# Per-subject token projection followed by a grouped top-4 mixture-of-experts feed-forward layer

A Trainium2 kernel in raw Bass, and a series of changes to it. Each change is traced through the code, then its result is given.

The kernel projects 32 tiles of 128 tokens with per-subject weights, routes each token to 4 of 16 experts, and then runs 32 shared-expert tiles followed by 143 routed tiles through one feed-forward pipeline. PE does the transposes (except those of the routed inputs, which DVE does in `turn_x`) and the split-precision matmuls, ACT the SiLU and the PSUM copies, and DVE the routing, the low-part splits and the gating product `mix`. Pool gathers token rows into the eight slots of `tok_ring` and scatter-adds results from the four slots of `y_ring`, while SP moves weights and has `shuffle` spread each pair of gathered tiles into `x_duo` and `w_ring`. Each queue walks the tiles through its own static code and loops, and only counted semaphores such as `gathered`, `shuffled`, `hid_ready`, `y_ready` and `scatter_ok` order one queue against another.

## The inputs

The reference program's inputs, by name, type and shape:

~~~text
x: float32 [64, 64, 512]
itok_B_0_7: int32 [64]
fside_8xS_0: float32 [8, 64]
L0_cond_weights: float32 [8, 64, 64]
L0_ffn_gate_weight: float32 [16, 512]
L0_ffn_expert_bias: float32 [16]
L0_ffn_gate_proj: float32 [16, 256, 512]
L0_ffn_up_proj: float32 [16, 256, 512]
L0_ffn_down_proj: float32 [16, 512, 256]
L0_ffn_shared_gate: float32 [256, 512]
L0_ffn_shared_up: float32 [256, 512]
L0_ffn_shared_down: float32 [512, 256]
~~~

## The kernel

This version passes the check below. Parts that the changes do not touch are left out, as marked.

~~~python
from contextlib import ExitStack
import concourse.bass as bass
from concourse import mybir
F32 = mybir.dt.float32
F32R = mybir.dt.float32r
F16 = mybir.dt.float16
I32 = mybir.dt.int32
U32 = mybir.dt.uint32
ALU = mybir.AluOpType
ACT = mybir.ActivationFunctionType
AX = mybir.AxisListType
P = 128
B, C, H = 64, 64, 512
N = B * C
NT = N // P
E, TOPK = 16, 4
NG, GS, TOPG = 4, 4, 2
SCALING = 2.5
I = 256
HK, IK = H // P, I // P
UP = HK * 2 * I
EW = UP + IK * H
BC = 8
NB = NT // BC
BE = BC * E
SPLITS = 3
NS = 8
NR = (N * TOPK + E * (P - 1)) // P
NRP = NR + NR % 2
RING = 8
YRING = 4
AHEAD = 14
SHUFFLE_AHEAD = 10
EARLY_AHEAD = 6
QUADS = 4
Q = P // QUADS
DUO_TILES = 2
SPREADS = QUADS + 1
WRING = 2 * RING
SP_PACK = 4
SP_BITS = 6
PAD_SETS = 4
PADS = PAD_SETS * P
PIECES = 3
PW = EW // PIECES
LAST_PIECE = (2 * SPLITS - 1) * PIECES - 1
ENTRIES = 2
PAIRS = ENTRIES * TOPK
DUO = 2
ENTRY_RING = 4
X_CHUNK = 4
BIG = 3.0e38
(GROUPS, TOP_EXPERTS, TIES, COUNTS, WEIGHTS, RANKS, TAKE_TURNS, STARTS, KEYS, WORDS, COLUMNS, TABLES, SLOTS,
 TOP_SLOTS, PLACES) = range(15)
ENTRY_STEPS = {14: (0,), 15: (1, 2), 16: (3,), 17: (4, 5), 18: (6,), 19: (7, 8), 20: (9,), 21: (10, 11),
               22: (12,), 23: (13, 14), 24: (15,)}
N_GROUPS = NT // ENTRIES
FILL_IDX = 25
PE_POS = {18: 0, 26: 1}
PE_POS_FFN = {1: 2, 4: 3}
PE_WORDS, READ_WORDS = 12, 13
PE_SP_WORDS, READ_SP_WORDS = 13, 14
SHARED_LOAD = 8
SHARED_HIGH = {16: 0, 19: 1, 22: 2}
PAD_STORES = 10
PAIR_TABLES = 4
HIGHS = {17: (1, 0), 18: (1, 1), 19: (1, 2), 20: (2, 0), 21: (2, 1), 22: (2, 2)}
LOWS = {25: ((1, 0),), 26: ((1, 1), (1, 2)), 27: ((2, 0), (2, 1)), 28: ((2, 2),)}
RAW_LOADS = {14: 1, 15: 2, 28: 3, 30: 4}
X_COPIES = {1: 1, 5: 2, 9: 3, 13: 4, 17: 5, 21: 6, 25: 7}
FIRST_X_COPY = 30
FIRST_H_LOAD = 3
WEIGHTS_STORE = 3
FIRST_GATHER = 23
class Tile:
    def __init__(self, rnd, slot):
        self.rnd, self.slot = rnd, slot
    def __add__(self, d):
        return Tile(self.rnd + (self.slot + d) // RING, (self.slot + d) % RING)
    def done(self, d=0):
        return self.rnd * RING + (self.slot + d)
def tile_at(n):
    return Tile(n // RING, n % RING)
def run_tiles(eng, first, head, rounds, tail, step):
    for n in range(first, first + head):
        step(tile_at(n), n, n - first)
    start = first + head
    unroll = 2
    with eng.bass.Fori(0, rounds // unroll, engines=[eng.engine], hint_back_edge=True) as turn:
        for j in range(unroll * RING):
            step(Tile(turn * unroll + (start + j) // RING, (start + j) % RING), None, j)
    start += RING * rounds
    for n in range(start, start + tail):
        step(tile_at(n), n, n - start)
def build(nc, x, itok, fside, cond_w, gate_w, expert_bias, ffn_w, out):
    x_rows = x.rearrange("b c t -> (b c) t")
    h_rows = nc.dram_tensor("h_rows", [N + PADS, H + E], F32).ap()
    with ExitStack() as ctx:
        def sb(name, shape, dt=F32):
            return ctx.enter_context(nc.sbuf_tensor(name, shape, dt))
        def ps(name):
            return ctx.enter_context(nc.psum_tensor(name, [P, 512], F32))
        def sem(name):
            return ctx.enter_context(nc.semaphore(name))
# ... lines 105 to 118 left out
        itok8 = sb("itok8", [NS, B], I32)
        subj1h = sb("subj1h", [NS, B])
        fside2 = sb("fside2", [NS, 2 * C])
        bias_tok = sb("bias_tok", [P, NT])
        gate_sb = sb("gate_sb", [P, HK * E])
        ebias = sb("ebias", [P, E])
        raw_w = sb("raw_w", [P, 2 * EW])
        split_w = sb("split_w", [P, SPLITS * 2 * EW], F32R)
        cond_sb = sb("cond_sb", [P, NS * C])
        x_ring = sb("x_ring", [P, RING, H])
        cw_ring = sb("cw_ring", [P, RING, P])
        tok_ring = sb("tok_ring", [P, RING, H + E])
        w_ring = sb("w_ring", [P, WRING, E])
        aT = sb("aT", [P, 2, H])
        xT_hi = sb("xT_hi", [P, 2, H], F32R)
        xT_lo = sb("xT_lo", [P, 2, H], F32R)
        silu, hid = aT[:, :, 0:I], aT[:, :, I:2 * I]
        hidT_hi = sb("hidT_hi", [P, 2, I], F32R)
        hidT_lo = sb("hidT_lo", [P, 2, I], F32R)
        y_ring = sb("y_ring", [P, YRING, H])
        x_duo = x_ring[:].rearrange("p (d w) h -> p d (w h)", w=DUO_TILES).rearrange(
            "p d (j w e) -> p d j w e", j=QUADS, w=DUO_TILES)
        zeros = y_ring[:].rearrange("p r h -> p (r h)")[:, 0:H + E]
        scores = sb("scores", [P, NT * E])
        def home(flat, size):
# ... lines 144 to 189 left out
        ROWS = 12
# ... lines 191 to 275 left out
        xposed = sem("xposed")
        shuffled = [sem(f"shuffled{s}") for s in range(RING // DUO_TILES)]
        turned = sem("turned")
        xT_ready = sem("xT_ready")
        gu_done = sem("gu_done")
        silu_ready = sem("silu_ready")
        hid_ready = sem("hid_ready")
        hid_xposed = sem("hid_xposed")
        hidT_ready = sem("hidT_ready")
        down_done = sem("down_done")
        y_ready = sem("y_ready")
        SMALL = 2 * 16
        TURNS = (NR - RING) // (2 * RING) * 2
        FFN = (0, NT + NR - RING * TURNS - 1, TURNS, 1)
        EARLY = (0, NT + 2 * RING, TURNS - 2, NR - RING * TURNS)
        LAST = NT + NR - 1
        def split_slot(raw_piece, split_piece):
            at = split_piece * PW
            return (raw_w[:, bass.ds(raw_piece * PW, PW)], split_w[:, bass.ds(at, PW)],
                    split_w[:, bass.ds(at + EW, PW)])
        def first_piece(turn, j):
            return split_slot(turn % 2 * PIECES + j, turn * 2 * PIECES + j)
        def y_round(t):
            return t.rnd * (RING // YRING) + t.slot // YRING
        def rows(t, ap):
            return ap[bass.ds(t.done() * P, P), 0:H]
        def is_shared(n):
            return n is not None and n < NT
        block = ctx.enter_context(nc.Block())
        @block.sync
        def _(sp):
# ... lines 307 to 312 left out
            def load_x(n):
                t = tile_at(n)
                sp.wait_ge(cond_done, t.done(1 - RING))
                sp.dma_start(x_ring[:, t.slot, :], rows(t, x_rows)).then_inc(x_in[t.slot], 16)
            def load_h(n):
                t = tile_at(n)
                if n < RING:
                    sp.wait_ge(h_stored[t.slot], 16 * (NT // RING))
                    sp.wait_ge(a_xposed, NT - RING + n + 1)
                else:
                    sp.wait_ge(xposed, n - RING + 1)
                sp.dma_start(tok_ring[:, t.slot, 0:H], rows(t, h_rows)).then_inc(h_loaded[t.slot], 16)
            for n in range(NT):
                t = tile_at(n)
                if n + RING < NT:
                    load_x(n + RING)
                if n == SHARED_LOAD:
                    sp.dma_start(raw_w[:, 0:EW], ffn_w[E]).then_inc(shared_loaded, 16)
                sp.wait_ge(h_ready, n + 1)
                sp.dma_start(rows(t, h_rows), tok_ring[:, t.slot, 0:H]).then_inc(h_stored[t.slot], 16)
                if n >= NT - RING + FIRST_H_LOAD:
                    load_h(n - (NT - RING + FIRST_H_LOAD))
            for n in range(RING - FIRST_H_LOAD, RING - 1):
                load_h(n)
            def load_raw(turn, odd):
                expert = sp.value_load(order[0:1, bass.ds(turn, 1)], min_val=0, max_val=E - 1)
                sp.dma_start(raw_w[:, bass.ds(odd * EW, EW)],
                             ffn_w[bass.ds(expert, 1), :, :].rearrange("o p w -> (o p) w")
                             ).then_inc(raw_loaded, 16)
            def shuffle(t, n, w_slot, tiles):
                if n is None or n >= NT + RING:
                    sp.wait_ge(turned, t.done(tiles - NT - RING))
                    sp.sem_inc(sp_clear, 1)
                for k in range(tiles):
                    sp.wait_ge(gathered[t.slot + k], (t.rnd - (NT // RING - 1)) * 16)
                    sp.sem_inc(sp_clear, 1)
                duo = t.slot // DUO_TILES
                for quad in range(QUADS):
                    q = quad * Q
                    x_part = x_duo[q:q + Q, duo, :, 0:tiles, :]
                    sp.dma_start(x_part.rearrange("b j w e -> b (j w) e") if tiles == DUO_TILES else x_part[:, :, 0, :],
                                 tok_ring[:, t.slot:t.slot + tiles, quad * P:(quad + 1) * P]
                                 ).then_inc(shuffled[duo], 16)
                sp.dma_start(w_ring[:, w_slot:w_slot + tiles, :], tok_ring[:, t.slot:t.slot + tiles, H:H + E]
                             ).then_inc(shuffled[duo], 16)
            def shared_step(t, n):
                if n in RAW_LOADS:
                    turn = RAW_LOADS[n]
                    if turn == 1:
                        sp.wait_ge(order_ready, 1)
                    else:
                        sp.wait_ge(low_done, PIECES * (turn - 1))
                        sp.wait_ge(raw_loaded, 16 * (turn - 1))
                    load_raw(turn, turn % 2)
                if n + RING - 1 < NT:
                    load_h(n + RING - 1)
            kept = []
            def routed_step(t, n):
                k = t.slot % SP_PACK
                if k == 0:
                    kept[:] = [sp.value_load(sp_word[0:1, bass.ds(
                        t.rnd * (RING // SP_PACK) + (t.slot // SP_PACK - NT // SP_PACK), 1)])]
                word = (kept[0] >> (SP_BITS * k)) & ((1 << SP_BITS) - 1)
                with sp.If(word):
                    turn = (word >> 1).with_bounds(min_val=0, max_val=E)
                    with sp.If(turn):
                        sp.wait_ge(low_done, (turn + 1) * PIECES)
                        sp.sem_inc(sp_clear, 1)
                        sp.wait_ge(raw_loaded, (turn + 1) * 16)
                        sp.sem_inc(sp_clear, 1)
                        load_raw(turn + 2, turn & 1)
                    with sp.If(word & 1):
                        for d in range(1, YRING):
                            before_t = t + -d
                            sp.wait_ge(scattered[before_t.slot % YRING], (y_round(before_t) + 2) * 16)
                            sp.sem_inc(sp_clear, 1)
                    sp.sem_inc(sp_clear, 1)
                sp.wait_ge(y_ready, t.done(1))
                sp.sem_inc(scatter_ok, 1)
            def step(t, n, j):
                if t.slot % DUO_TILES == 0:
                    if n is None:
                        shuffle(t + SHUFFLE_AHEAD, None, (j + SHUFFLE_AHEAD) % WRING, DUO_TILES)
                    else:
                        spread_from = EARLY_AHEAD if n <= NT else SHUFFLE_AHEAD
                        spread_to = EARLY_AHEAD if n < NT else SHUFFLE_AHEAD
                        for m in range(n + spread_from, n + spread_to + 1, DUO_TILES):
                            if NT <= m <= LAST:
                                shuffle(tile_at(m), m, m % WRING, 1 if m == LAST else DUO_TILES)
                if is_shared(n):
                    shared_step(t, n)
                else:
                    if n == NT:
                        sp.wait_ge(sp_words_ready, 1)
                    routed_step(t, n)
            run_tiles(sp, *EARLY, step)
        @block.gpsimd
        def _(pool):
            count = [0]
            def link(ins):
                count[0] += 1
                ins.then_inc(pool_step, 1)
                pool.wait_ge(pool_step, count[0])
# ... lines 416 to 418 left out
            def iota(out_ap, pattern, base, per_partition):
                link(pool.iota(out_ap, pattern, base=base, channel_multiplier=per_partition,
                               allow_small_or_imprecise_dtypes=True))
            iota(part_no[:], [[0, 1]], 0, 1)
            pool.sem_inc(consts, 1)
# ... lines 424 to 437 left out
            def clear_pads():
                for k in range(2):
                    pads = slice(N + k * (PADS // 2), N + (k + 1) * (PADS // 2))
                    pool.dma_start(h_rows[pads, :].rearrange("(s p) e -> p s e", p=P),
                                   zeros.unsqueeze(1).to_broadcast([P, PAD_SETS // 2, H + E])
                                   ).then_inc(scattered[2 * k], 16)
                    pool.dma_start(out[pads, :].rearrange("(s p) e -> p s e", p=P),
                                   zeros[:, 0:H].unsqueeze(1).to_broadcast([P, PAD_SETS // 2, H])
                                   ).then_inc(scattered[2 * k + 1], 16)
            pool.wait_ge(blank, 4)
            pool.wait_ge(cond_loaded, 2 * 16)
            for n in range(NT):
                for half in range(2):
                    subject = pool.value_load(itok_row[0:1, 2 * n + half:2 * n + half + 1],
                                              min_val=0, max_val=NS - 1)
                    if half == 0 and n >= RING:
                        pool.wait_ge(cond_done, n + 1 - RING)
                    a, b = half * C, half * C + C
                    pool.tensor_copy(cw_ring[a:b, n % RING, a:b],
                                     cond_sb[a:b, bass.ds(subject * C, C)]).then_inc(cond_w_ready, 1)
                if n == PAIR_TABLES:
                    pool.wait_ge(cond_w_ready, 2 * (n + 1))
                    late_consts()
                elif n == PAD_STORES:
                    clear_pads()
            def gather(r):
                if r >= RING:
                    pool.wait_ge(shuffled[r % RING // DUO_TILES], 16 * SPREADS * (r // RING))
                pool.indirect_dma_start(tok_ring[:, r % RING, :], None, h_rows[:, :],
                                        bass.IndirectOffsetOnAxis(idx_all[:, r:r + 1], 0)
                                        ).then_inc(gathered[r % RING], 16)
            def scatter(r):
                pool.indirect_dma_start(out[:, :], bass.IndirectOffsetOnAxis(idx_all[:, r:r + 1], 0),
                                        y_ring[:, r % YRING, :], None, compute_op=ALU.add
                                        ).then_inc(scattered[r % YRING], 16)
            for n in range(NT):
                t = tile_at(n)
                s = t.slot % YRING
                pool.wait_ge(y_ready, n + 1)
                pool.wait_ge(x_copied[n // X_CHUNK], 16)
# ... lines 478 to 481 left out
                                   ).then_inc(weights_stored, 16)
                if n == FIRST_GATHER:
                    pool.wait_ge(weights_stored, 16)
                    pool.wait_ge(slots_ready, 1)
                    for s in range(YRING):
                        pool.wait_ge(scattered[s], 16)
                    for s in range(RING):
                        pool.wait_ge(h_stored[s], 16 * (NT // RING))
                if FIRST_GATHER <= n < FIRST_GATHER + RING:
                    r = n - FIRST_GATHER
                    pool.wait_ge(xposed, NT - RING + r + 1)
                    gather(r)
            for r in range(RING, AHEAD):
                gather(r)
            for s in range(YRING):
                pool.wait_ge(scattered[s], 16 * (NT // YRING + 1))
            for r in range(NR):
                if r + AHEAD < NR:
                    gather(r + AHEAD)
                pool.wait_ge(scatter_ok, r + 1)
                scatter(r)
            for s in range(YRING):
                pool.wait_ge(scattered[s], 16 * ((NT + NR + YRING - 1 - s) // YRING + 1))
        @block.scalar
        def _(act):
            for n in range(RING):
                if n == 2:
                    act.wait_ge(cond_loaded, 2 * 16)
                act.dma_start(x_ring[:, n, :], rows(tile_at(n), x_rows)).then_inc(x_in[n], 16)
            act.wait_ge(blank, 2)
            act.activation(warm[:], ones[:, 0:1], ACT.Sigmoid)
            def copy_x(k):
                chunk = slice(k * X_CHUNK * P, (k + 1) * X_CHUNK * P)
                act.dma_start(out[chunk, :], x_rows[chunk, :]).then_inc(x_copied[k], 16)
            act.wait_ge(bias_ready, 2)
            def split_high(turn, j):
                raw, high, low = first_piece(turn, j)
                act.activation(high, raw, ACT.Copy).then_inc(high_ready, 1)
            for n in range(NT + 2):
                t = tile_at(n)
                if n < NT:
                    act.wait_ge(cond_done, n + 1)
                    if n >= RING:
                        act.wait_ge(h_stored[t.slot], t.rnd * 16)
                        act.wait_ge(a_xposed, n + 1 - RING)
                    act.activation(tok_ring[:, t.slot, 0:H], psY[n % 2][:], ACT.Identity,
                                   bias=bias_tok[:, n:n + 1]).then_inc(h_ready, 1)
                if 1 <= n <= NT:
# ... lines 530 to 544 left out
            def copy_xT(t, n):
                if is_shared(n):
                    act.wait_ge(xposed, t.done(1))
                else:
                    act.wait_ge(turned, t.done(1 - NT))
                if n is None or n >= 2:
                    act.wait_ge(gu_done, t.done(-1))
                act.activation(xT_hi[:, t.slot % 2, :], psT[t.slot % 2][:], ACT.Copy).then_inc(xhi_ready, 1)
            def copy_hidT(t, n):
                act.wait_ge(hid_xposed, t.done(1))
                if n is None or n >= 2:
                    act.wait_ge(down_done, t.done(-1))
                act.activation(hidT_hi[:, t.slot % 2, :], psH[:, 0:I], ACT.Copy).then_inc(hidhi_ready, 1)
# ... lines 558 to 565 left out
            def next_weights(t, word):
                turn = (word >> 8) & 31
                raw_piece, split_piece = word & 7, (word >> 3) & 31
                def piece(k):
                    raw, high, low = split_slot((raw_piece + k).with_bounds(min_val=0, max_val=2 * PIECES - 1),
                                                (split_piece + k).with_bounds(min_val=0, max_val=LAST_PIECE))
                    act.activation(high, raw, ACT.Copy).then_inc(high_ready, 1)
                with act.If(turn):
                    act.wait_ge(raw_loaded, turn * 16)
                    act.sem_inc(act_clear, 1)
                    piece(0)
                    more_pieces = word >> 13
                    with act.If(more_pieces):
                        act.wait_ge(down_done, t.done(-1))
                        piece(1)
                        with act.If(more_pieces >> 1):
                            piece(2)
                            act.sem_inc(act_clear, 1)
                        act.sem_inc(act_clear, 1)
                    act.sem_inc(act_clear, 1)
            def step(t, n, j):
                if n is None or n >= 3:
                    copy_y(t + -3, None if n is None else n - 3)
                if n is None or n < LAST:
                    copy_xT(t + 1, None if n is None else n + 1)
                if n == NT:
                    act.wait_ge(words_ready, 1)
                if not is_shared(n):
                    word = act.value_load(act_word[0:1, bass.ds(t.done(-NT), 1)])
                act.wait_ge(gu_done, t.done(1))
                if n is None or n >= 2:
                    act.wait_ge(hid_ready, t.done(-1))
                act.activation(silu[:, t.slot % 2, :], psGU[t.slot % 2][:, 0:I], ACT.Silu
                               ).then_inc(silu_ready, 1)
                if n != 0:
                    copy_hidT(t + -1, None if n is None else n - 1)
                if not is_shared(n):
                    next_weights(t, word)
                elif n in HIGHS:
                    turn, j = HIGHS[n]
                    if j == 0:
                        act.wait_ge(raw_loaded, 16 * turn)
                    split_high(turn, j)
                if n in X_COPIES:
                    copy_x(X_COPIES[n])
            copy_xT(tile_at(0), 0)
            act.activation(warm[:], ones[:, 0:1], ACT.Silu)
            run_tiles(act, *FFN, step)
            copy_hidT(tile_at(LAST), LAST)
            for n in range(LAST - 2, LAST + 1):
                copy_y(tile_at(n), n)
        @block.tensor
        def _(pe):
            pe.wait_ge(consts, 1)
            def bias():
                pe.wait_ge(subj_ready, 1)
                subj = subj1h[:, :].rearrange("n (c two) -> n two c", two=2)
                for half in range(2):
                    mm = pe.matmul(psH[:, half * NT:(half + 1) * NT], fside2[:], subj[:, half, :],
                                   start=True, stop=True)
                mm.then_inc(bias_ps, 1)
            def transposes(dst, src, parts):
                for k in range(parts):
                    mm = pe.transpose(dst[:, k * P:(k + 1) * P], src[:, k * P:(k + 1) * P], ident[:])
                return mm
            def positions(b):
# ... lines 632 to 634 left out
                if b > 0:
                    pe.wait_ge(pos_read, b)
                pe.matmul(psM[:, 0:BE], before[:], mask[:, b, NG:, :].rearrange("p c e -> p (c e)"), start=True, stop=False)
                mm = pe.matmul(psM[:, 0:BE], ones[:], cum[:, b * BC:(b + 1) * BC, :].rearrange("p c e -> p (c e)"),
                               start=False, stop=True)
                if b == NB - 1:
                    mm = pe.matmul(psM[:, BE:BE + E], ones[:], cum[:, NT, :], start=True, stop=True)
                mm.then_inc(pos_done, 1)
            for n in range(NT + 2):
                t = tile_at(n)
                if n < NT:
                    pe.wait_ge(x_in[t.slot], (t.rnd + 1) * 16)
                    pe.wait_ge(cond_w_ready, 2 * (n + 1))
                    if n >= 2:
                        pe.wait_ge(h_ready, n - 1)
                    pe.matmul(psY[n % 2][:], cw_ring[:, t.slot, :], x_ring[:, t.slot, :],
                              start=True, stop=True).then_inc(cond_done, 1)
                if n == 0:
                    bias()
                elif n == 2:
                    pe.wait_ge(small_loaded, SMALL)
                if 1 <= n <= NT:
                    pe.wait_ge(h_ready, n)
                    if n >= 3:
                        pe.wait_ge(a_xT_ready, n - 2)
                    transposes(psT[(n - 1) % 2], tok_ring[:, (n - 1) % RING, 0:H], HK).then_inc(a_xposed, 1)
                if n >= 2:
                    pe.wait_ge(a_xT_ready, n - 1)
# ... lines 663 to 672 left out
                def sums(at, *terms):
                    for k, (column, rows_e) in enumerate(terms):
                        mm = pe.matmul(psM[0:1, at:at + rows_e.shape[1]], column, rows_e[:, :],
                                       start=(k == 0), stop=(k == len(terms) - 1))
                    return mm
                def col(k):
                    return e_cols[:, k:k + 1]
# ... lines 680 to 684 left out
            def sp_table():
                pe.wait_ge(words_ready, 1)
                pe.wait_ge(order_ready, 1)
                pe.matmul(psM[0:1, 0:NRP], e_cols[:, USED:USED + 1], first[:], start=True, stop=False)
                pe.matmul(psM[0:1, 0:NRP], raw_col[:], prep_ends[:], start=False, stop=True
                          ).then_inc(sp_words_summed, 1)
            def xpose(t, n):
                pe.wait_ge(h_loaded[t.slot], (t.rnd + 1) * 16)
                if n >= 2:
                    pe.wait_ge(xT_ready, t.done(-1))
                transposes(psT[t.slot % 2], tok_ring[:, t.slot, 0:H], HK).then_inc(xposed, 1)
            def xpose_hid(t, n):
                pe.wait_ge(hid_ready, t.done(1))
                if n is None or n >= 1:
                    pe.wait_ge(hidT_ready, t.done())
                transposes(psH, hid[:, t.slot % 2, :], IK).then_inc(hid_xposed, 1)
            def weights(t, n):
                if is_shared(n):
                    return lambda col: split_w[:, col:col + H], None
                word = pe.value_load(pe_word[0:1, bass.ds(t.done(-NT), 1)])
                at = pe.snap((word >> 6).with_bounds(min_val=0, max_val=SPLITS - 1) * (2 * EW))
                return lambda col: split_w[:, bass.ds(at + col, H)], word & 63
            def split_product(dst, high, low, slot, parts, w, col):
                for k in range(parts):
                    c = slice(k * P, (k + 1) * P)
                    for a, at in ((high, 0), (high, EW), (low, 0)):
                        mm = pe.matmul(dst, a[:, slot, c], w(at + col + k * H), start=(k == 0 and a is high and at == 0),
                                       stop=(k == parts - 1 and a is low))
                return mm
            def gate_up(t, n, w, needed):
                if needed is not None:
                    pe.wait_ge(low_done, needed)
                pe.wait_ge(xT_ready, t.done(1))
                if n is None or n >= 2:
                    pe.wait_ge(hid_ready, t.done(-1))
                split_product(psGU[t.slot % 2][:], xT_hi, xT_lo, t.slot % 2, HK, w, 0).then_inc(gu_done, 1)
            def down(t, n, w):
                pe.wait_ge(hidT_ready, t.done(1))
                if n is None or n >= 2:
                    pe.wait_ge(y_ready, t.done(-1))
                split_product(psY[t.slot % 2][:], hidT_hi, hidT_lo, t.slot % 2, IK, w, UP).then_inc(down_done, 1)
# ... lines 726 to 741 left out
            def step(t, n, j):
                if j == 0:
                    kept.clear()
                if n == NT:
                    pe.wait_ge(words_ready, 1)
                at, needed = weights(t, n)
                kept.append(at)
                if n is not None and n + 1 < NT:
                    xpose(t + 1, n + 1)
                gate_up(t, n, kept[-1], needed)
                if n != 0:
                    xpose_hid(t + -1, None if n is None else n - 1)
                if n in PE_POS_FFN:
                    positions(PE_POS_FFN[n])
                elif n == PE_WORDS:
                    word_tables()
                elif n == PE_SP_WORDS:
                    sp_table()
                if is_shared(n):
                    for g in ENTRY_STEPS.get(n - 1, ()):
                        fill_slots(g)
                if n is None or n >= 2:
                    down(t + -2, None if n is None else n - 2,
                         kept[-3] if j >= 2 else weights(t + -2, None if n is None else n - 2)[0])
# ... lines 766 to 771 left out
        def _(v):
            count = [0]
            def put(ins):
                count[0] += 1
                ins.then_inc(dve, 1)
            def settle():
                v.wait_ge(dve, count[0])
            def link(ins):
                put(ins)
                settle()
            def tt(o, a, b, op):
                put(v.tensor_tensor(o, a, b, op))
            def ts(o, a, s1, s2, op0, op1=None):
                if op1 is None:
                    put(v.tensor_scalar(o, a, s1, s2, op0))
                else:
                    put(v.tensor_scalar(o, a, s1, s2, op0, op1))
            def stt(o, a, scalar, b, op0, op1):
                put(v.scalar_tensor_tensor(out=o, in0=a, scalar=scalar, in1=b, op0=op0, op1=op1))
            def per_chunk(ap, n):
                return ap.rearrange("p (c n) -> p c n", n=n)
            def spread(ap, n):
                return ap.unsqueeze(2).to_broadcast([ap.shape[0], ap.shape[1], n])
            def over_chunks(ap, chunks):
                return ap.unsqueeze(1).to_broadcast([ap.shape[0], chunks, ap.shape[1]])
# ... lines 797 to 819 left out
            def batch(table, b):
                return table[:, b * BE:(b + 1) * BE]
# ... lines 822 to 899 left out
            def read_positions(b):
                v.wait_ge(pos_done, b + 1)
                v.tensor_copy(batch(pos, b), psM[:, 0:BE]).then_inc(pos_read, 1)
# ... lines 903 to 908 left out
            def of_e(ap):
                return ap.unsqueeze(2).to_broadcast([P, E, E])
            def of_j(ap):
                return ap.unsqueeze(1).to_broadcast([P, E, E])
# ... lines 913 to 990 left out
            def expert_columns():
                tt(e_prod[:], e_rows[0:E, :, :], ident[0:E, 0:E].unsqueeze(1).to_broadcast([E, ROWS, E]), ALU.mult)
                tt(raw_prod[:], sp_raw[0:E, :], ident[0:E, 0:E], ALU.mult)
                settle()
                put(v.tensor_reduce(e_cols[:], e_prod[:], AX.X, ALU.add))
                put(v.tensor_reduce(raw_col[:], raw_prod[:], AX.X, ALU.add))
                settle()
            def tile_tables():
                tiles = iota_tile[0:E, 0:NR]
                def col(k):
                    return e_cols[:, k:k + 1]
                ts(begun[:], tiles, col(START), col(USED), ALU.is_ge, ALU.mult)
                ts(over[:], tiles, col(END), col(NOT_LAST), ALU.is_ge, ALU.mult)
                ts(first[:], iota_tile[0:E, :], col(START), None, ALU.is_equal)
                ts(from_prep[:], tiles, col(PREP), None, ALU.is_ge)
                ts(prep_ends[:], iota_tile[0:E, :], col(PREP_END), None, ALU.is_equal)
                ts(takes[:], iota_tile[0:E, 0:E + SPLITS + 2], col(TURN), None, ALU.is_equal)
                settle()
                tt(running[:], begun[:], over[:], ALU.subtract)
                stt(preparing[:], tiles, col(PREP_END), from_prep[:], ALU.is_le, ALU.mult)
                settle()
                v.scalar_tensor_tensor(out=piece_no[:], in0=tiles, scalar=col(PREP), in1=preparing[:],
                                       op0=ALU.subtract, op1=ALU.mult).then_inc(tables_ready, 1)
                settle()
            def read_words():
                v.wait_ge(words_summed, 1)
                v.tensor_copy(order[:], psM[0:1, 3 * NR:3 * NR + E + SPLITS + 2]).then_inc(order_ready, 1)
                v.tensor_copy(words[:], psM[0:1, 0:3 * NR]).then_inc(words_ready, 1)
# ... lines 1019 to 1037 left out
            def top_slots():
                for c in range(NT):
                    put(v.max(top8[:, c, :], slot_e[:, c * E:(c + 1) * E]))
                settle()
# ... lines 1042 to 1056 left out
                def duos(ap, n):
                    return ap.rearrange("p (d q) -> p d q", q=DUO).unsqueeze(2).to_broadcast(
                        [P, PAIRS // DUO, n, DUO])
                def every(ap):
                    return ap.unsqueeze(1).to_broadcast([P, PAIRS // DUO, ap.shape[1], DUO])
# ... lines 1062 to 1066 left out
            def split_low(turn, j):
                raw, high, low = first_piece(turn, j)
                v.wait_ge(high_ready, PIECES * turn + j + 1)
                v.tensor_tensor(low, raw, high.bitcast(F32), ALU.subtract).then_inc(low_done, 1)
            def fill_idx():
                v.wait_ge(table_done, N_GROUPS)
                put(v.tensor_copy(table[:], psM[:, 0:NR]))
                settle()
                stt(table_up[:], table[:], 0.0, table[:], ALU.is_gt, ALU.subtract)
                stt(table_pad[:], table[:], 0.0, pad_rows[:, 0:NR], ALU.is_equal, ALU.mult)
                settle()
                ts(table_up[:], table_up[:], -1.0, float(N // 2), ALU.mult, ALU.add)
                settle()
                v.tensor_tensor(idx_all[:], table_up[:], table_pad[:], ALU.add).then_inc(slots_ready, 1)
            def split_x(t):
                v.wait_ge(xhi_ready, t.done(1))
                v.tensor_tensor(xT_lo[:, t.slot % 2, :], psT[t.slot % 2][:], xT_hi[:, t.slot % 2, :].bitcast(F32),
                                ALU.subtract).then_inc(xT_ready, 1)
            def turn_x(t):
                v.wait_ge(xT_ready, t.done(-1))
                v.wait_ge(shuffled[t.slot // DUO_TILES], (t.rnd - (NT // RING - 1)) * 16 * SPREADS)
                v.transpose(psT[t.slot % 2][:].rearrange("p (k b j) -> p k j b", k=HK, j=QUADS),
                            x_duo[:, t.slot // DUO_TILES, :, t.slot % DUO_TILES, :].rearrange(
                                "p j (k a) -> p k j a", k=HK)).then_inc(turned, 1)
            def split_hid(t):
                v.wait_ge(hidhi_ready, t.done(1))
                v.tensor_tensor(hidT_lo[:, t.slot % 2, :], psH[:, 0:I], hidT_hi[:, t.slot % 2, :].bitcast(F32),
                                ALU.subtract).then_inc(hidT_ready, 1)
            def mix(t, n, w_slot, expert):
                v.wait_ge(silu_ready, t.done(1))
                if n is None or n >= 2:
                    v.wait_ge(hid_xposed, t.done(-1))
                half = t.slot % 2
                gate, up = silu[:, half, :], psGU[half][:, I:2 * I]
                if expert is None:
                    ins = v.tensor_tensor(hid[:, half, :], gate, up, ALU.mult)
                else:
                    ins = v.scalar_tensor_tensor(out=hid[:, half, :], in0=gate,
                                                 scalar=w_ring[:, w_slot, bass.ds(expert, 1)],
                                                 in1=up, op0=ALU.mult, op1=ALU.mult)
                ins.then_inc(hid_ready, 1)
            def next_weights(word):
                level = (word >> 12) & 63
                raw_piece, split_piece = (word >> 4) & 7, (word >> 7) & 31
                def piece(k):
                    raw, high, low = split_slot((raw_piece + k).with_bounds(min_val=0, max_val=2 * PIECES - 1),
                                                (split_piece + k).with_bounds(min_val=0, max_val=LAST_PIECE))
                    v.wait_ge(high_ready, level + k)
                    v.sem_inc(dve_clear, 1)
                    v.tensor_tensor(low, raw, high.bitcast(F32), ALU.subtract).then_inc(low_done, 1)
                with v.If(level):
                    piece(0)
                    more_pieces = word >> 18
                    with v.If(more_pieces):
                        piece(1)
                        with v.If(more_pieces >> 1):
                            piece(2)
                            v.sem_inc(dve_clear, 1)
                        v.sem_inc(dve_clear, 1)
                    v.sem_inc(dve_clear, 1)
            def route_part(n):
                if n == READ_WORDS:
                    read_words()
                elif n == READ_SP_WORDS:
                    read_sp_words()
                if n == GROUPS:
                    route_groups(NB - 1)
                elif n == TOP_EXPERTS:
                    top_experts(NB - 1)
                elif n == TIES:
                    chosen_experts(NB - 1)
                elif n == COUNTS:
                    read_positions(NB - 2)
                    count_slots(NB - 1)
                elif n == WEIGHTS:
                    route_weights(NB - 1)
                elif n == RANKS:
                    expert_ranks()
                elif n == TAKE_TURNS:
                    expert_turns()
                elif n == STARTS:
                    expert_starts()
                elif n == KEYS:
                    expert_keys()
                elif n == WORDS:
                    expert_words()
                elif n == COLUMNS:
                    expert_columns()
                elif n == TABLES:
                    tile_tables()
                elif n == SLOTS:
                    token_slots()
                elif n == TOP_SLOTS:
                    top_slots()
                elif n == PLACES:
                    slot_places()
                elif n == FILL_IDX:
                    fill_idx()
                for g in ENTRY_STEPS.get(n, ()):
                    make_entries(g)
                for turn, j in LOWS.get(n, ()):
                    split_low(turn, j)
            def step(t, n, j):
                expert = None
                if n == NT:
                    v.wait_ge(words_ready, 1)
                    v.wait_ge(low_done, PIECES * SPLITS)
                if not is_shared(n):
                    word = v.value_load(dve_word[0:1, bass.ds(t.done(-NT), 1)])
                    expert = word & (E - 1)
                if n is None or n < LAST:
                    split_x(t + 1)
                if n is None or NT - 2 <= n < LAST - 1:
                    turn_x(t + 2)
                if is_shared(n):
                    route_part(n)
                mix(t, n, (j if n is None else n) % WRING, expert)
                if n != 0:
                    split_hid(t + -1)
                if not is_shared(n):
                    next_weights(word)
            route_groups(0)
            top_experts(0)
            chosen_experts(0)
            count_slots(0)
            route_weights(0)
            route_groups(1)
            top_experts(1)
            chosen_experts(1)
# ... lines 1196 to 1205 left out
            route_weights(2)
            split_x(tile_at(0))
            run_tiles(v, *EARLY, step)
            split_hid(tile_at(LAST))
def kernel(x, itok_B_0_7, fside_8xS_0, L0_cond_weights, L0_ffn_gate_weight, L0_ffn_expert_bias,
           L0_ffn_gate_proj, L0_ffn_up_proj, L0_ffn_down_proj, L0_ffn_shared_gate, L0_ffn_shared_up,
           L0_ffn_shared_down):
    import numpy as np
    import concourse.bacc as bacc
    from concourse.bass_utils import run_bass_kernel_spmd as run
    def columns(w):
        e, n, k = w.shape
        return w.transpose(0, 2, 1).reshape(e, k // P, P, n).transpose(0, 2, 1, 3)
    def quad_columns(w):
        e, n, k = w.shape
        return w.transpose(0, 2, 1).reshape(e, QUADS, HK, Q, n).transpose(0, 1, 3, 2, 4).reshape(e, P, HK, n)
    def both(gate, up, order):
        return np.concatenate([order(np.asarray(gate)), order(np.asarray(up))], axis=3).reshape(-1, P, UP)
# ... lines 1224 to 1227 left out
    arrays = {
        "x": np.ascontiguousarray(x),
        "itok": np.ascontiguousarray(itok_B_0_7),
        "fside": np.tile(np.asarray(fside_8xS_0), (1, 2)),
        "cond_w": np.tile(np.asarray(L0_cond_weights).transpose(1, 0, 2).reshape(C, NS * C), (2, 1)),
# ... lines 1233 to 1237 left out
    args = [nc.dram_tensor(n, a.shape, mybir.dt.from_np(a.dtype), kind="ExternalInput").ap()
            for n, a in arrays.items()]
    out = nc.dram_tensor("out", [N + PADS, H], F32, kind="ExternalOutput").ap()
# ... lines 1241 to 1244 left out
~~~

## The check

Each version is built for the chip and then run in the instruction-level simulator with its race detector on. The run must end, and the outputs must be finite and agree with the reference within bounds. A version can fail by a data race (a PSUM bank conflict among them), a semaphore race, a deadlock, NaN or inf, wrong values, a read of memory that it has not written, or a refusal by the build. The simulator fills memory that was never written with NaN and refuses most reads of bytes that still belong to an earlier tile.

## Change 1, to the kernel above

This one passes the check and is taken as given; some later changes start from it.

~~~diff
--- before.py
+++ after.py
@@ -86,7 +86,7 @@
         step(tile_at(n), n, n - first)
     start = first + head
     unroll = 2
-    with eng.bass.Fori(0, rounds // unroll, engines=[eng.engine], hint_back_edge=True) as turn:
+    with eng.Fori(0, rounds // unroll) as turn:
         for j in range(unroll * RING):
             step(Tile(turn * unroll + (start + j) // RING, (start + j) % RING), None, j)
     start += RING * rounds
~~~

## Change 2, to the kernel above

~~~diff
--- before.py
+++ after.py
@@ -497,6 +497,7 @@
                 pool.wait_ge(scattered[s], 16 * (NT // YRING + 1))
             for r in range(NR):
                 if r + AHEAD < NR:
+                    pool.wait_ge(hid_ready, NT + r + AHEAD - RING + 1)
                     gather(r + AHEAD)
                 pool.wait_ge(scatter_ok, r + 1)
                 scatter(r)
~~~

The change adds a wait on `hid_ready` in the Pool queue before each `gather(r + AHEAD)` of the routed loop. Two things are to be checked: whether `mix` can post `NT + r + AHEAD - RING + 1` increments while `scatter(r)` and all later Pool work are unissued, and whether the `shuffled` wait in `gather` still covers every read of the `tok_ring` slot being refilled.

The threshold is 39 + r, posted by `mix` of tile 38 + r. That DVE step first runs `turn_x` of tile 40 + r, whose duo reaches routed tile r + 9 at most; gathers through r + 13 are issued. SP starts that shuffle by its step 32 + r, ahead of that step's `routed_step`. On ACT, `silu` of tile 38 + r follows `copy_y` of tile 35 + r, whose `y_ring` slot, one of four, was last used by tile 31 + r. That is `scatter(r - 1)`, issued one iteration earlier, or a shared tile's for r = 0. Weights come ahead: `RAW_LOADS` covers turns 1 to 4, and `load_raw(turn + 2, turn & 1)` looks two experts on; SP's own `scattered` wait for `scatter(r)` comes at its step 33 + r at the earliest, after that step's `load_raw`. The wait is met without `scatter(r)`; its last value, 167, is below the 175 posts.

`gather(r + AHEAD)` refills the slot of routed tile r + 6, read by the five transfers of `shuffle`; `mix` reads `w_ring` instead. `gather` still waits for `16 * SPREADS * (r // RING)`, 80 for every earlier round. The next round's shuffle cannot add to that count, since it awaits this gather on `gathered`. Every read is covered.

Verdict: it passes the check.

Result: the version passed the check.

## Change 3, on top of change 1

~~~diff
--- before.py
+++ after.py
@@ -491,8 +491,8 @@
                     r = n - FIRST_GATHER
                     pool.wait_ge(xposed, NT - RING + r + 1)
                     gather(r)
-            for r in range(RING, AHEAD):
-                gather(r)
+            pool.wait_ge(hid_ready, NT + 1)
+            gather(RING)
             for s in range(YRING):
                 pool.wait_ge(scattered[s], 16 * (NT // YRING + 1))
             for r in range(NR):
~~~

The change replaces the loop that calls `gather` for `RING` up to `AHEAD` with a wait on `hid_ready` and one call, `gather(RING)`. Two things are to be checked: whether `mix` can bring `hid_ready` to `NT + 1` with only the earlier gathers issued, and whether every tile from `RING` to `NR - 1` is gathered once, so that `gathered` meets the waits in `shuffle`.

Gathers 0 to 7 are issued in Pool's shared loop, at n = 23 to 30. `mix` of tile 32 posts the count `NT + 1` = 33. Its DVE step runs `turn_x` of tile 34 first, which needs gathers 2 and 3 and the shuffle SP starts in step 28. All of that exists, so the `hid_ready` wait passes and `gather(8)` is issued.

The routed loop gathers `r + AHEAD`, from 14 upward. With the loop over `RING` to `AHEAD` gone, tiles 9 to 13 have no gather. In step 32 SP runs `shuffle` for tiles 38, 40 and 42. For the duo at 40, round 5, it waits for `gathered[0]` and `gathered[1]` to reach (5 - 3) * 16 = 32. `gather(8)` lifts the first, but `gathered[1]` holds only the 16 from `gather(1)`.

The next gather into slot 1 is 17, at r = 3. Pool issues 14 at r = 0 and then waits for `scatter_ok` >= 1. SP posts that at the end of `routed_step` for tile 32, which follows the blocked `shuffle`. SP waits for Pool's fourth iteration and Pool waits for SP inside its first: a deadlock.

Verdict: it deadlocks.

Result: the version deadlocked.

~~~text
DeadlockException: Deadlock detected!
simulate(): machine quiescent with 7 timeline(s) still parked — deadlock:
  Core 0: SP waits for PL, PL waits for SP.
  The program has branches, so an instruction said to be still to come may never run.
  Core 0: SP is stuck at I-347 (EventSemaphore, just before kernel.py:353): gathered1 (Sem170) is 16 and must be >= 32. PL I-5258 (DMACopy, kernel.py:466) would add 16, but comes 11 instructions after I-5237, where PL is stuck; 15 more instructions would add to it.
  Core 0: PL is stuck at I-5237 (RegisterMove, just before kernel.py:470): scatter_ok (Sem181) is 0 and must be >= 1. SP I-431 (EventSemaphore) would add 1, but comes 39 instructions after I-347, where SP is stuck; 46 more instructions would add to it.
[cut]
~~~

## Change 4, on top of change 1

~~~diff
--- before.py
+++ after.py
@@ -29,14 +29,11 @@
 NRP = NR + NR % 2
 RING = 8
 YRING = 4
-AHEAD = 14
-SHUFFLE_AHEAD = 10
-EARLY_AHEAD = 6
+AHEAD = 9
+SHUFFLE_AHEAD = 6
 QUADS = 4
 Q = P // QUADS
 DUO_TILES = 2
-SPREADS = QUADS + 1
-WRING = 2 * RING
 SP_PACK = 4
 SP_BITS = 6
 PAD_SETS = 4
@@ -128,7 +125,6 @@
         x_ring = sb("x_ring", [P, RING, H])
         cw_ring = sb("cw_ring", [P, RING, P])
         tok_ring = sb("tok_ring", [P, RING, H + E])
-        w_ring = sb("w_ring", [P, WRING, E])
         aT = sb("aT", [P, 2, H])
         xT_hi = sb("xT_hi", [P, 2, H], F32R)
         xT_lo = sb("xT_lo", [P, 2, H], F32R)
@@ -339,22 +335,19 @@
                 sp.dma_start(raw_w[:, bass.ds(odd * EW, EW)],
                              ffn_w[bass.ds(expert, 1), :, :].rearrange("o p w -> (o p) w")
                              ).then_inc(raw_loaded, 16)
-            def shuffle(t, n, w_slot, tiles):
+            def shuffle(t, n, tiles):
                 if n is None or n >= NT + RING:
                     sp.wait_ge(turned, t.done(tiles - NT - RING))
                     sp.sem_inc(sp_clear, 1)
                 for k in range(tiles):
                     sp.wait_ge(gathered[t.slot + k], (t.rnd - (NT // RING - 1)) * 16)
                     sp.sem_inc(sp_clear, 1)
-                duo = t.slot // DUO_TILES
                 for quad in range(QUADS):
                     q = quad * Q
-                    x_part = x_duo[q:q + Q, duo, :, 0:tiles, :]
+                    x_part = x_duo[q:q + Q, t.slot // DUO_TILES, :, 0:tiles, :]
                     sp.dma_start(x_part.rearrange("b j w e -> b (j w) e") if tiles == DUO_TILES else x_part[:, :, 0, :],
                                  tok_ring[:, t.slot:t.slot + tiles, quad * P:(quad + 1) * P]
-                                 ).then_inc(shuffled[duo], 16)
-                sp.dma_start(w_ring[:, w_slot:w_slot + tiles, :], tok_ring[:, t.slot:t.slot + tiles, H:H + E]
-                             ).then_inc(shuffled[duo], 16)
+                                 ).then_inc(shuffled[t.slot // DUO_TILES], 16)
             def shared_step(t, n):
                 if n in RAW_LOADS:
                     turn = RAW_LOADS[n]
@@ -390,15 +383,9 @@
                 sp.wait_ge(y_ready, t.done(1))
                 sp.sem_inc(scatter_ok, 1)
             def step(t, n, j):
-                if t.slot % DUO_TILES == 0:
-                    if n is None:
-                        shuffle(t + SHUFFLE_AHEAD, None, (j + SHUFFLE_AHEAD) % WRING, DUO_TILES)
-                    else:
-                        spread_from = EARLY_AHEAD if n <= NT else SHUFFLE_AHEAD
-                        spread_to = EARLY_AHEAD if n < NT else SHUFFLE_AHEAD
-                        for m in range(n + spread_from, n + spread_to + 1, DUO_TILES):
-                            if NT <= m <= LAST:
-                                shuffle(tile_at(m), m, m % WRING, 1 if m == LAST else DUO_TILES)
+                m = None if n is None else n + SHUFFLE_AHEAD
+                if t.slot % DUO_TILES == 0 and (m is None or NT <= m <= LAST):
+                    shuffle(t + SHUFFLE_AHEAD, m, 1 if m == LAST else DUO_TILES)
                 if is_shared(n):
                     shared_step(t, n)
                 else:
@@ -461,8 +448,6 @@
                 elif n == PAD_STORES:
                     clear_pads()
             def gather(r):
-                if r >= RING:
-                    pool.wait_ge(shuffled[r % RING // DUO_TILES], 16 * SPREADS * (r // RING))
                 pool.indirect_dma_start(tok_ring[:, r % RING, :], None, h_rows[:, :],
                                         bass.IndirectOffsetOnAxis(idx_all[:, r:r + 1], 0)
                                         ).then_inc(gathered[r % RING], 16)
@@ -491,8 +476,8 @@
                     r = n - FIRST_GATHER
                     pool.wait_ge(xposed, NT - RING + r + 1)
                     gather(r)
-            for r in range(RING, AHEAD):
-                gather(r)
+            pool.wait_ge(hid_ready, NT + 1)
+            gather(RING)
             for s in range(YRING):
                 pool.wait_ge(scattered[s], 16 * (NT // YRING + 1))
             for r in range(NR):
@@ -1084,7 +1069,7 @@
                                 ALU.subtract).then_inc(xT_ready, 1)
             def turn_x(t):
                 v.wait_ge(xT_ready, t.done(-1))
-                v.wait_ge(shuffled[t.slot // DUO_TILES], (t.rnd - (NT // RING - 1)) * 16 * SPREADS)
+                v.wait_ge(shuffled[t.slot // DUO_TILES], (t.rnd - (NT // RING - 1)) * 16 * QUADS)
                 v.transpose(psT[t.slot % 2][:].rearrange("p (k b j) -> p k j b", k=HK, j=QUADS),
                             x_duo[:, t.slot // DUO_TILES, :, t.slot % DUO_TILES, :].rearrange(
                                 "p j (k a) -> p k j a", k=HK)).then_inc(turned, 1)
@@ -1092,7 +1077,7 @@
                 v.wait_ge(hidhi_ready, t.done(1))
                 v.tensor_tensor(hidT_lo[:, t.slot % 2, :], psH[:, 0:I], hidT_hi[:, t.slot % 2, :].bitcast(F32),
                                 ALU.subtract).then_inc(hidT_ready, 1)
-            def mix(t, n, w_slot, expert):
+            def mix(t, n, expert):
                 v.wait_ge(silu_ready, t.done(1))
                 if n is None or n >= 2:
                     v.wait_ge(hid_xposed, t.done(-1))
@@ -1102,7 +1087,7 @@
                     ins = v.tensor_tensor(hid[:, half, :], gate, up, ALU.mult)
                 else:
                     ins = v.scalar_tensor_tensor(out=hid[:, half, :], in0=gate,
-                                                 scalar=w_ring[:, w_slot, bass.ds(expert, 1)],
+                                                 scalar=tok_ring[:, t.slot, bass.ds(expert + H, 1)],
                                                  in1=up, op0=ALU.mult, op1=ALU.mult)
                 ins.then_inc(hid_ready, 1)
             def next_weights(word):
@@ -1180,7 +1165,7 @@
                     turn_x(t + 2)
                 if is_shared(n):
                     route_part(n)
-                mix(t, n, (j if n is None else n) % WRING, expert)
+                mix(t, n, expert)
                 if n != 0:
                     split_hid(t + -1)
                 if not is_shared(n):
~~~

The change removes `w_ring`, lets `mix` read its scalar from `tok_ring`, shortens `AHEAD` and `SHUFFLE_AHEAD`, and replaces the `shuffled` wait in `gather` with one `hid_ready` wait before `gather(RING)`. Two things are to be checked: whether the `shuffled` counts in `turn_x` match the transfers `shuffle` issues, and whether `mix` has read a `tok_ring` slot before `gather(r + AHEAD)` rewrites it.

`shuffle` now starts four transfers per duo, each adding 16 to `shuffled[t.slot // DUO_TILES]`, so a round adds 64. `turn_x` waits for `(t.rnd - (NT // RING - 1)) * 16 * QUADS`: 64 for round 4, 128 for round 5. The next round's transfers into a duo are held back by `turned`, so the wait equals everything issued and proves all four quads landed. This place holds.

`mix` now reads `tok_ring[:, t.slot, bass.ds(expert + H, 1)]` on DVE, as the last reader of the slot. Pool waits for `hid_ready` >= 33, which `mix` of tile 32 posts, and `gather(RING)` may refill slot 0. Then, at r = 0, `gather(9)` goes out with only the `scattered` waits, 16 * 9 for the pad stores and the shared tiles, in between. It writes slot 1, which holds routed tile 1, that is tile 33. Its `mix` posts count 34, and Pool has waited only for 33.

The transfers out of slot 1 are covered, since `turn_x` of tile 32 preceded that `mix`. The DVE scalar read is not: the gather can replace the weights of tile 33 before `mix` reads them. This is a data race on `tok_ring`.

Verdict: it fails with a data race.

Result: the version failed with a data race.

~~~text
RaceCondition: Single-core race (core 0)
WRITE(tok_ring) without proper synchronization with prior op READ(tok_ring) which is DVE instruction #466, but this WRITE is only synchronized with DVE instructions through #462. The current op is SDMA packets on SWDGE queue 0 (qPoolDynamic) engines 0,1,2,3,4,5,6,7,8,9,10,11,12,13,14,15 (#46 on engine 0).
Prior Instruction I-16099 : DVE TensorScalarPtr out=[dt.float32@aT_set+768:[[1024, 128], [1, 256]]] in=[dt.float32@aT_set+512:[[1024, 128], [1, 256]], dt.float32@tok_ring_set:R[DVE_tmp_16106][[4224, 128], [1, 1]], dt.float32@psGU1_set+256:[[512, 128], [1, 256]]] op0=AluOpType.mult reverse0=False op1=AluOpType.mult reverse1=False apply_transpose=False is_tensor_scalar_addr=False is_scalar_tensor_tensor=True is_tensor_tensor_scan=False negate_second_output=False  update:S[hid_ready]++1
[cut]
~~~

## Change 5, to the kernel above

~~~diff
--- before.py
+++ after.py
@@ -461,8 +461,6 @@
                 elif n == PAD_STORES:
                     clear_pads()
             def gather(r):
-                if r >= RING:
-                    pool.wait_ge(shuffled[r % RING // DUO_TILES], 16 * SPREADS * (r // RING))
                 pool.indirect_dma_start(tok_ring[:, r % RING, :], None, h_rows[:, :],
                                         bass.IndirectOffsetOnAxis(idx_all[:, r:r + 1], 0)
                                         ).then_inc(gathered[r % RING], 16)
@@ -491,8 +489,8 @@
                     r = n - FIRST_GATHER
                     pool.wait_ge(xposed, NT - RING + r + 1)
                     gather(r)
-            for r in range(RING, AHEAD):
-                gather(r)
+            pool.wait_ge(hid_ready, NT + 1)
+            gather(RING)
             for s in range(YRING):
                 pool.wait_ge(scattered[s], 16 * (NT // YRING + 1))
             for r in range(NR):
~~~

The change drops the `shuffled` wait from `gather` and replaces the loop of gathers from `RING` to `AHEAD` with a `hid_ready` wait and `gather(RING)`. Two things are to be checked: whether the transfers of `shuffle` have finished reading a `tok_ring` slot before `gather` rewrites it, and whether every tile that `shuffle` awaits on `gathered` has a gather issued for it.

The readers of a routed `tok_ring` slot are the five transfers of `shuffle` on SP's queue; the gathers that refill it run on Pool's. Without its `shuffled` wait, `gather` relies on `pool.wait_ge(hid_ready, NT + 1)`, that is `mix` of tile 32. DVE runs `turn_x` of tile 34 before it, so `shuffled[0]` and `shuffled[1]` have reached 80, and `gather(RING)` into slot 0 is ordered.

At r = 0 Pool next issues `gather(14)` into slot 6, which holds routed tile 6, tile 38. SP starts the shuffle of that duo, index 3, in step 32. No wait on Pool's path touches `shuffled[3]`: the `scattered` waits concern pad stores and shared tiles, and `scatter_ok` is awaited only afterwards. The gather can overwrite rows that SP's transfers are still reading, a data race on `tok_ring`.

The second place is broken too. The routed loop starts at 14, so tiles 9 to 13 have no gather, and SP would stall in the shuffle of tile 40 waiting for `gathered[1]` >= 32. The race is met first: the shuffle of tile 38 precedes that stall on SP, and `gather(14)` precedes Pool's `scatter_ok` wait.

Verdict: it fails with a data race.

Result: the version failed with a data race.

~~~text
RaceCondition: Single-core race (core 0)
WRITE(tok_ring) without proper synchronization with prior op READ(tok_ring) that updates shuffled3 to 16, but this WRITE only waited on shuffled3 >= 0. Both are SDMA packets (numbered per (queue, engine) ring, over the whole run, in the order their producers registered them): prior is packets on HWDGE queue of SP (qSPDynamicHW) engines 0,1,2,3,4,5,6,7,8,9,10,11,12,13,14,15 (#114 on engine 0); current is packets on SWDGE queue 0 (qPoolDynamic) engines 0,1,2,3,4,5,6,7,8,9,10,11,12,13,14,15 (#46 on engine 0): different DMA queues, and nothing but a waited semaphore orders packets across queues. R [cut]
[cut]
~~~

## Change 6, on top of change 1

~~~diff
--- before.py
+++ after.py
@@ -35,8 +35,6 @@
 QUADS = 4
 Q = P // QUADS
 DUO_TILES = 2
-SPREADS = QUADS + 1
-WRING = 2 * RING
 SP_PACK = 4
 SP_BITS = 6
 PAD_SETS = 4
@@ -128,7 +126,6 @@
         x_ring = sb("x_ring", [P, RING, H])
         cw_ring = sb("cw_ring", [P, RING, P])
         tok_ring = sb("tok_ring", [P, RING, H + E])
-        w_ring = sb("w_ring", [P, WRING, E])
         aT = sb("aT", [P, 2, H])
         xT_hi = sb("xT_hi", [P, 2, H], F32R)
         xT_lo = sb("xT_lo", [P, 2, H], F32R)
@@ -339,22 +336,19 @@
                 sp.dma_start(raw_w[:, bass.ds(odd * EW, EW)],
                              ffn_w[bass.ds(expert, 1), :, :].rearrange("o p w -> (o p) w")
                              ).then_inc(raw_loaded, 16)
-            def shuffle(t, n, w_slot, tiles):
+            def shuffle(t, n, tiles):
                 if n is None or n >= NT + RING:
                     sp.wait_ge(turned, t.done(tiles - NT - RING))
                     sp.sem_inc(sp_clear, 1)
                 for k in range(tiles):
                     sp.wait_ge(gathered[t.slot + k], (t.rnd - (NT // RING - 1)) * 16)
                     sp.sem_inc(sp_clear, 1)
-                duo = t.slot // DUO_TILES
                 for quad in range(QUADS):
                     q = quad * Q
-                    x_part = x_duo[q:q + Q, duo, :, 0:tiles, :]
+                    x_part = x_duo[q:q + Q, t.slot // DUO_TILES, :, 0:tiles, :]
                     sp.dma_start(x_part.rearrange("b j w e -> b (j w) e") if tiles == DUO_TILES else x_part[:, :, 0, :],
                                  tok_ring[:, t.slot:t.slot + tiles, quad * P:(quad + 1) * P]
-                                 ).then_inc(shuffled[duo], 16)
-                sp.dma_start(w_ring[:, w_slot:w_slot + tiles, :], tok_ring[:, t.slot:t.slot + tiles, H:H + E]
-                             ).then_inc(shuffled[duo], 16)
+                                 ).then_inc(shuffled[t.slot // DUO_TILES], 16)
             def shared_step(t, n):
                 if n in RAW_LOADS:
                     turn = RAW_LOADS[n]
@@ -390,15 +384,9 @@
                 sp.wait_ge(y_ready, t.done(1))
                 sp.sem_inc(scatter_ok, 1)
             def step(t, n, j):
-                if t.slot % DUO_TILES == 0:
-                    if n is None:
-                        shuffle(t + SHUFFLE_AHEAD, None, (j + SHUFFLE_AHEAD) % WRING, DUO_TILES)
-                    else:
-                        spread_from = EARLY_AHEAD if n <= NT else SHUFFLE_AHEAD
-                        spread_to = EARLY_AHEAD if n < NT else SHUFFLE_AHEAD
-                        for m in range(n + spread_from, n + spread_to + 1, DUO_TILES):
-                            if NT <= m <= LAST:
-                                shuffle(tile_at(m), m, m % WRING, 1 if m == LAST else DUO_TILES)
+                m = None if n is None else n + SHUFFLE_AHEAD
+                if t.slot % DUO_TILES == 0 and (m is None or NT <= m <= LAST):
+                    shuffle(t + SHUFFLE_AHEAD, m, 1 if m == LAST else DUO_TILES)
                 if is_shared(n):
                     shared_step(t, n)
                 else:
@@ -461,8 +449,6 @@
                 elif n == PAD_STORES:
                     clear_pads()
             def gather(r):
-                if r >= RING:
-                    pool.wait_ge(shuffled[r % RING // DUO_TILES], 16 * SPREADS * (r // RING))
                 pool.indirect_dma_start(tok_ring[:, r % RING, :], None, h_rows[:, :],
                                         bass.IndirectOffsetOnAxis(idx_all[:, r:r + 1], 0)
                                         ).then_inc(gathered[r % RING], 16)
@@ -491,12 +477,13 @@
                     r = n - FIRST_GATHER
                     pool.wait_ge(xposed, NT - RING + r + 1)
                     gather(r)
-            for r in range(RING, AHEAD):
-                gather(r)
+            pool.wait_ge(hid_ready, NT + 1)
+            gather(RING)
             for s in range(YRING):
                 pool.wait_ge(scattered[s], 16 * (NT // YRING + 1))
             for r in range(NR):
                 if r + AHEAD < NR:
+                    pool.wait_ge(hid_ready, NT + r + AHEAD - RING + 1)
                     gather(r + AHEAD)
                 pool.wait_ge(scatter_ok, r + 1)
                 scatter(r)
@@ -1084,7 +1071,7 @@
                                 ALU.subtract).then_inc(xT_ready, 1)
             def turn_x(t):
                 v.wait_ge(xT_ready, t.done(-1))
-                v.wait_ge(shuffled[t.slot // DUO_TILES], (t.rnd - (NT // RING - 1)) * 16 * SPREADS)
+                v.wait_ge(shuffled[t.slot // DUO_TILES], (t.rnd - (NT // RING - 1)) * 16 * QUADS)
                 v.transpose(psT[t.slot % 2][:].rearrange("p (k b j) -> p k j b", k=HK, j=QUADS),
                             x_duo[:, t.slot // DUO_TILES, :, t.slot % DUO_TILES, :].rearrange(
                                 "p j (k a) -> p k j a", k=HK)).then_inc(turned, 1)
@@ -1092,7 +1079,7 @@
                 v.wait_ge(hidhi_ready, t.done(1))
                 v.tensor_tensor(hidT_lo[:, t.slot % 2, :], psH[:, 0:I], hidT_hi[:, t.slot % 2, :].bitcast(F32),
                                 ALU.subtract).then_inc(hidT_ready, 1)
-            def mix(t, n, w_slot, expert):
+            def mix(t, n, expert):
                 v.wait_ge(silu_ready, t.done(1))
                 if n is None or n >= 2:
                     v.wait_ge(hid_xposed, t.done(-1))
@@ -1102,7 +1089,7 @@
                     ins = v.tensor_tensor(hid[:, half, :], gate, up, ALU.mult)
                 else:
                     ins = v.scalar_tensor_tensor(out=hid[:, half, :], in0=gate,
-                                                 scalar=w_ring[:, w_slot, bass.ds(expert, 1)],
+                                                 scalar=tok_ring[:, t.slot, bass.ds(expert + H, 1)],
                                                  in1=up, op0=ALU.mult, op1=ALU.mult)
                 ins.then_inc(hid_ready, 1)
             def next_weights(word):
@@ -1180,7 +1167,7 @@
                     turn_x(t + 2)
                 if is_shared(n):
                     route_part(n)
-                mix(t, n, (j if n is None else n) % WRING, expert)
+                mix(t, n, expert)
                 if n != 0:
                     split_hid(t + -1)
                 if not is_shared(n):
~~~

The change removes `w_ring`, has `mix` read its scalar from `tok_ring`, and replaces the `shuffled` wait in `gather` and the loop of early gathers with `hid_ready` waits and `gather(RING)`. Two things are to be checked: whether every tile from `RING` to `NR - 1` is gathered once, and whether each `tok_ring` slot holds its own tile's weights until `mix` reads them.

`AHEAD` stays 14, so Pool gathers 0 to 8 and then 14 upward; tiles 9 to 13 have no gather. SP would miss them at step 30, whose `shuffle` of tile 40 needs `gathered[1]` >= 32.

`gather(r + AHEAD)` refills the slot of routed tile r + 6 after `hid_ready` reaches 39 + r, the post of that tile's `mix`; `gather(RING)` follows the post of tile 32. The weights survive until they are read.

A circle closes before step 30. `SHUFFLE_AHEAD` is 10 from the start, so in step 28 SP runs `shuffle` of tile 38 and waits for `gathered[7]`. Pool issues `gather(7)` at n = 30, after `y_ready` >= 31. ACT posts that in `copy_y` of tile 30, at the head of its step 33. In step 32 ACT runs `next_weights`; `HIGHS` has handled turns 1 and 2, so it wants turn 3 and `raw_loaded` >= 48. Only 32 is there, because `RAW_LOADS` puts turn 3 in SP's `shared_step` of tile 28, behind the blocked `shuffle`. SP waits for Pool, Pool for ACT, and ACT for SP: a deadlock.

Verdict: it deadlocks.

Result: the version deadlocked.

~~~text
DeadlockException: Deadlock detected!
simulate(): machine quiescent with 5 timeline(s) still parked — deadlock:
  Core 0: PL waits for ACT, ACT waits for SP, SP waits for PL.
  The program has branches, so an instruction said to be still to come may never run.
  Core 0: PL is stuck at I-5189 (EventSemaphore, just before kernel.py:464): y_ready (Sem198) is 30 and must be >= 31. ACT I-7073 (Activation, kernel.py:552) would add 1, but comes 23 instructions after I-6999, where ACT is stuck; 32 more instructions would add to it.
  Core 0: ACT is stuck at I-6999 (EventSemaphore): raw_loaded (Sem114) is 32 and must be >= 48. SP I-321 (DMACopy, kernel.py:336) would add 16, but comes 10 instructions after I-301, where SP is stuck; 48 more instructions would add to it.
[cut]
~~~
